# A change to a kernel

A Trainium2 kernel in raw Bass. Each change is traced through the code before it is run; then its result is given, and at the end why.

## The inputs

From the reference program:

~~~python
kernel_name = 'mk_adj_preln_d1_adj_256_335a5b'
_drawn_inputs = setup_inputs
def setup_inputs(seed: int = 0):
    np.random.seed(seed)
    _w = jnp.asarray
    def _rec_inputs():
        import jax
        import jax.numpy as jnp
        _gk = jax.random.key(seed)
        x = -0.000929 + 1 * jax.random.normal(jax.random.fold_in(_gk, 1), (8192, 256), jnp.float32)
        _a = jax.random.bernoulli(jax.random.fold_in(_gk, 2), 0.00390625, (8192, 8192))
        _a = jnp.logical_or(_a, jnp.eye(8192, dtype=bool))
        _af = _a.astype(jnp.float32)
        _af = _af * jax.random.uniform(jax.random.fold_in(_gk, 3), (8192, 8192), jnp.float32, 0.05, 1)
        adj = _af
        return x, adj
    x, adj = _rec_inputs()
    def _L0_gnn_setup():
        import jax, jax.numpy as jnp
        import numpy as np
        N = 4096
        IN = 256
        H = 8
        D = 32
        ALPHA = 0.2
        key = jax.random.key(seed)
        ks = jax.random.split(key, 9)
        xav = lambda k, sh: jax.random.normal(k, sh, jnp.float32) * np.float32(np.sqrt(2.0 / (sh[0] + sh[-1])))
        return {'x': jax.random.normal(ks[0], (N, IN), jnp.float32), 'adj_matrix': jax.random.uniform(ks[1], (N, N), jnp.float32), 'W': xav(ks[2], (H * D, IN)), 'We': xav(ks[3], (H, 1)), 'be': jnp.zeros((H,), jnp.float32), 'a_src': xav(ks[4], (H, D)), 'a_dst': xav(ks[5], (H, D)), 'Wr': xav(ks[6], (H * D, IN)), 'br': jnp.zeros((H * D,), jnp.float32)}
    _L0_gnn_all = _L0_gnn_setup()
    _L0_gnn_in = {k: v for k, v in _L0_gnn_all.items() if k in ('W', 'We', 'be', 'a_src', 'a_dst', 'Wr', 'br', )}
    del _L0_gnn_all
    return {
        "x": x,
        "adj": adj,
        "L0_gnn_W": _L0_gnn_in["W"],
        "L0_gnn_We": _L0_gnn_in["We"],
        "L0_gnn_be": _L0_gnn_in["be"],
        "L0_gnn_a_src": _L0_gnn_in["a_src"],
        "L0_gnn_a_dst": _L0_gnn_in["a_dst"],
        "L0_gnn_Wr": _L0_gnn_in["Wr"],
        "L0_gnn_br": _L0_gnn_in["br"],
    }
def setup_inputs(seed=0):
    import zlib
    import numpy as np
    out = dict(_drawn_inputs(seed))
    spreads = {'L0_gnn_be': (0.0, 0.8), 'L0_gnn_br': (0.0, 0.1)}
    factors = {'L0_gnn_We': 3.947, 'L0_gnn_a_src': 2.776}
    for name, (base, spread) in spreads.items():
        noise = np.random.default_rng([zlib.crc32(name.encode()), seed]).standard_normal(out[name].shape)
        drawn = base * np.exp(spread * noise) if base else spread * noise
        out[name] = jnp.asarray(drawn.astype(out[name].dtype))
    for name, factor in factors.items():
        out[name] = (out[name] * factor).astype(out[name].dtype)
    return out
~~~

## The kernel

This version passes the check below. Parts that the changes do not touch are left out, as marked.

~~~python
import concourse.bass as bass
from concourse import mybir
from contextlib import ExitStack
F32 = mybir.dt.float32
BF16 = mybir.dt.bfloat16
U32 = mybir.dt.uint32
I32 = mybir.dt.int32
ALU = mybir.AluOpType
ACT = mybir.ActivationFunctionType
AX = mybir.AxisListType
P = 128
ALPHA = 0.2
EPS = 1e-5
SEG = 256
SLOTS = 64
SHORT = 48
FIRM = 40
# ... lines 18 to 23 stand in the diff
FLOOR = -5.0e37
CHUNK = 64
MAIN, SLOW = 0, 1
def build(nc, x, adj, W, We, be, a_src, a_dst, Wr, br, out):
    N, IN = x.shape
# ... lines 29 to 45 stand in the diff
            return ctx.enter_context(nc.sbuf_tensor(name, shape, dt))
        def ps(name, shape):
            return ctx.enter_context(nc.psum_tensor(name, shape, F32))
# ... lines 49 to 54 stand in the diff
        s_src = sb("s_src", [P, T, H])
        gath = sb("gath", [P, ROWS * C])
        used = [T * IN]
        def before(*shape):
            n = 1
            for k in shape:
                n *= k
            used[0] += n
# ... lines 63 to 93 stand in the diff
        sgn = sb("sgn", [P, CNT], BF16)
        npos = sb("npos", [P, 2, NCNT])
        kept = sb("kept", [P, 2])
        worst = sb("worst", [1, 2])
        cut = sb("cut", [1, 3])
        cum = sb("cum", [1, 2, 3])
        plan = sb("plan", [1, 2, 3], U32)
        flags = sb("flags", [1, T])
# ... lines 102 to 105 left out
        dmax = sb("dmax", [P, H])
        corr = sb("corr", [P, H])
        gmax = sb("gmax", [P, H])
# ... lines 109 to 120 stand in the diff
        cells = gath[:, :].rearrange("p (a e) -> p a e", e=E)
        def row(b, s):
            return b * SHORT + s if s < SHORT else SHORT + s
        w_in = sem("w_in")
        x_in = [sem(f"x_in{q}") for q in range(XQ)]
        consts = sem("consts")
# ... lines 127 to 129 left out
        var_ok = sem("var_ok")
        std_ok = sem("std_ok")
        norm_ok = sem("norm_ok")
        hn_ok = sem("hn_ok")
        tr_ok = sem("tr_ok")
# ... lines 135 to 143 stand in the diff
        count_ok = sem("count_ok")
        kept_ok = sem("kept_ok")
        worst_tr = sem("worst_tr")
        plan_self = sem("plan_self")
        list_ok = sem("list_ok")
        rows_in = [[sem(f"rows_in{b}_{g}") for g in range(NG)] for b in range(2)]
        z_ok = sem("z_ok")
# ... lines 151 to 166 stand in the diff
        sl_sum = sem("sl_sum")
        sl_free = sem("sl_free")
        sl_o = sem("sl_o")
        sl_st = sem("sl_st")
        passed = {k: sem(f"passed_{k}") for k in ("sp", "pool", "act", "dve", "pe")}
        def wait_reg(eng, name, sm, value):
            eng.wait_ge(sm, value)
            eng.sem_inc(passed[name], 1)
        block = ctx.enter_context(nc.Block())
        @block.sync
        def _(sp):
            for n, (dst, src) in enumerate(((w_nat, W), (wr_nat, Wr))):
                sp.dma_start(dst[:, :, :], src.rearrange("(c p) i -> p c i", p=P)).then_inc(w_in, 16)
            with nc.allow_non_contiguous_dma(reason="small vectors"):
                for n, a in enumerate((a_src, a_dst)):
                    for c in range(KC):
# ... lines 183 to 207 stand in the diff
                sp.dma_start(adj_t[:, b, :], adj[bass.ds((t + 2) * P, P), :]).then_inc(adj_in[b], 16)
# ... lines 209 to 224 stand in the diff
            store_o(T - 1, (T - 1) % 2)
            for b in range(2):
                sp.wait_ge(o_st[b], 16 * (T // 2) + 16)
            sp.wait_ge(todo_ok, 1)
            flagged = sp.value_load(total[0:1, 0:1], min_val=0, max_val=T)
            with sp.If(flagged > 0):
                with sp.Fori(0, T) as t:
                    flag = sp.value_load(todo[0:1, t, 0:1], min_val=0, max_val=1)
# ... lines 233 to 260 stand in the diff
                                        ).then_inc(rows_in[b][s // GS], 16)
            def gather_tile(t, b):
                wait_reg(pool, "pool", list_ok, t + 1)
                longest = pool.value_load(plan[0:1, b, 0:1], min_val=0, max_val=SLOTS)
                for s in range(SLOTS):
# ... lines 266 to 269 left out
                    else:
                        with pool.If(longest > s):
                            if s % GS == 0:
                                wait_reg(pool, "pool", sum_ok, NG * t + 2 * NG)
                            gather(b, s)
            with pool.Fori(0, T // 2) as i:
                for b in range(2):
# ... lines 277 to 282 stand in the diff
            def norm(t, b):
                wait_reg(act, "act", tr_ok, t + 1)
                nc.scalar.activation(hn[:, b, :], x_sb[:, t, :], ACT.Relu, scale=rstd[:, bass.ds(t, 1)],
                                     bias=nmr[:, bass.ds(t, 1)]).then_inc(hn_ok, 1)
            norm(0, 0)
            norm(1, 1)
# ... lines 289 to 294 stand in the diff
                    norm(2 * i + b + 2, b)
# ... lines 296 to 311 stand in the diff
                for h in range(H):
                    last = nc.scalar.activation(s0[:, :, h], vlist[:, b, :].bitcast(F32), ACT.Identity,
                                                scale=we_row[:, h:h + 1], bias=s_src[:, t, h:h + 1])
                last.then_inc(score0_ok, 1)
            def exps(t, b):
                wait_reg(act, "act", z_ok, t + 1)
# ... lines 318 to 324 stand in the diff
                    count(2 * i + b + 1, 1 - b, 16 * (i + b) + 16)
                    score_edges(2 * i + b + 1, 1 - b)
# ... lines 327 to 333 left out
            with act.If(flagged > 0):
                with act.Fori(0, T) as t:
                    flag = act.value_load(todo[0:1, t, 0:1], min_val=0, max_val=1)
                    nth = act.value_load(todo[0:1, t, 1:2], min_val=0, max_val=T)
                    with act.If(flag > 0):
                        with act.Fori(0, NCH) as i:
                            wait_reg(act, "act", sl_z, nth * NCH + i + 1)
                            nc.scalar.activation(cells[:, 0:CHUNK * H, D], score0[:, 0, :], ACT.Exp)
# ... lines 342 to 347 stand in the diff
            for nat in (w_nat, wr_nat):
                for c in range(KC):
                    for k in range(KC):
                        if n >= 2:
                            pe.wait_ge(wtr_used, n - 1)
                        nc.tensor.transpose(p_tr[n % 2][:, 0:P], nat[:, c, k * P:(k + 1) * P],
                                            ident[:, :]).then_inc(wtr_ok, 1)
                        n += 1
            pe.wait_ge(diag_ok, 1)
            for k in range(KC):
                for c in range(KC):
                    last = nc.tensor.matmul(p_b[k][:, 0:2 * H], w_nat[:, c, k * P:(k + 1) * P], a_diag[:, c, :],
# ... lines 360 to 365 stand in the diff
                for k in range(KC):
                    last = nc.tensor.transpose(p_tr[b][:, k * P:(k + 1) * P], hn[:, b, k * P:(k + 1) * P], ident[:, :])
                last.then_inc(tr_ok, 1)
            tr(0, 0)
# ... lines 370 to 384 stand in the diff
                    project(2 * i + b, b)
# ... lines 386 to 405 stand in the diff
                    part(t, b, NS - 1, False, 1)
                    for g in range(NS, NG):
# ... lines 408 to 421 stand in the diff
                with pe.Fori(0, T) as t:
# ... lines 423 to 428 stand in the diff
                            for s in range(CHUNK):
                                last = nc.tensor.matmul(p_a[0][:, 0:C], ident[:, :], slots[:, s, :],
                                                        start=(s == 0), stop=(s == CHUNK - 1))
                            last.then_inc(sl_sum, 1)
        @block.vector
        def _(v):
# ... lines 435 to 443 stand in the diff
            V.memset(z[:, :], 0.0)
            V.memset(ords[:, :], 0.0)
            v.wait_ge(w_in, 16 * (5 + 2 * KC))
# ... lines 447 to 456 left out
            for is_r in range(2):
                for c in range(KC):
                    for k in range(KC):
                        v.wait_ge(wtr_ok, n + 1)
                        if is_r:
                            V.tensor_copy(wr_t[:, k, c * P:(c + 1) * P], p_tr[n % 2][:, 0:P]).then_inc(wtr_used, 1)
                        else:
                            V.tensor_copy(heads[:, k, c * HC:(c + 1) * HC, 0:D],
                                          p_tr[n % 2][:, 0:P].rearrange("p (h d) -> p h d", d=D)).then_inc(wtr_used, 1)
# ... lines 466 to 512 stand in the diff
                wait_reg(v, "dve", adj_in[b], loads)
                for n in range(NSEG):
                    V.max(top_v[:, 8 * n:8 * n + 8], adj_t[:, b, n * SEG:(n + 1) * SEG])
                v.drain()
                for n in range(NSEG):
                    last = V.max_index(top_j[:, 8 * n:8 * n + 8], top_v[:, 8 * n:8 * n + 8],
                                       adj_t[:, b, n * SEG:(n + 1) * SEG])
# ... lines 520 to 529 stand in the diff
                V.tensor_scalar(key_hi[:, :], code[:, :], 16, None, ALU.logical_shift_left)
                V.tensor_tensor(kept[:, 1:2], kept[:, 1:2], kept[:, 0:1], ALU.not_equal)
# ... lines 532 to 587 stand in the diff
                for s0, s1 in ((0, SHORT), (SHORT, n))[:1 + (n > SHORT)]:
                    V.tensor_tensor(z[:, s0 * H:s1 * H], score0[:, b, s0 * H:s1 * H],
# ... lines 590 to 595 left out
                V.tensor_reduce(gmax[:, :], zz.rearrange("p (s h) -> p h s", h=H), axis=AX.X, op=ALU.max)
                v.drain()
# ... lines 598 to 610 stand in the diff
                wait_reg(v, "dve", rows_in[b][NS - 1], upto_a)
                with v.If(longest > SHORT):
                    wait_reg(v, "dve", rows_in[b][NS], upto_b)
                    score(t, b, SLOTS)
                with v.Else():
                    score(t, b, SHORT)
                if prev is not None:
# ... lines 618 to 624 stand in the diff
                with v.Else():
# ... lines 626 to 654 stand in the diff
            V.tensor_copy(todo[0:1, :, 0], flags[0:1, :])
            v.drain()
# ... lines 657 to 661 left out
            with v.If(flagged > 0):
                with v.Fori(0, T) as t:
                    flag = v.value_load(todo[0:1, t, 0:1], min_val=0, max_val=1)
                    nth = v.value_load(todo[0:1, t, 1:2], min_val=0, max_val=T)
                    with v.If(flag > 0):
                        V.memset(m[:, 0, :], FLOOR)
                        V.memset(acc, 0.0)
                        with v.Fori(0, NCH) as i:
                            n = nth * NCH + i
                            s3 = [P, CHUNK, H]
# ... lines 672 to 679 stand in the diff
                            v.drain()
                            V.tensor_tensor(score0[:, 0, :], score0[:, 0, :], cells[:, 0:CHUNK * H, D], ALU.add)
# ... lines 682 to 695 left out
                            V.tensor_tensor(cells[:, 0:CHUNK * H, 0:D], cells[:, 0:CHUNK * H, 0:D],
                                            cells[:, 0:CHUNK * H, D:E].broadcast_to([P, CHUNK * H, D]), ALU.mult).then_inc(sl_w, 1)
                            V.tensor_tensor(a3, a3, bc(corr[:, :], [P, H, E], 2), ALU.mult)
                            wait_reg(v, "dve", sl_sum, n + 1)
# ... lines 700 to 708 stand in the diff
    import numpy as _np
    import concourse.bacc as _bacc
# ... lines 711 to 722 left out
~~~

## The check

Each version is built for the chip and then run in the instruction-level simulator with its race detector on. The run must end, and the outputs must be finite and agree with the reference within bounds. A version can fail by a data race, a semaphore race, a deadlock, NaN or inf, wrong values, a read of memory that it has not written, or a refusal by the build. The simulator fills memory that was never written with NaN and refuses most reads of bytes that still belong to an earlier tile.

## Change 1, to the kernel above

~~~diff
--- before.py
+++ after.py
@@ -18,6 +18,7 @@
 GS = 16
 NG = SLOTS // GS
 NS = SHORT // GS
+SHARE = 8
 ROWS = 2 * SHORT + SLOTS - SHORT
 CODE = 8192
 PAD = -3.0e38
@@ -29,17 +30,17 @@
     H, D = a_src.shape
     E = D + 1
     C = H * E
-    RS = IN + H
+    CS = C + H
     T = N // P
     NSEG = N // SEG
     KC = IN // P
     HC = H // KC
     XQ = 4
-    CNT = 1024
+    CNT = 512
     NCNT = N // CNT
     NCH = N // CHUNK
     h_rows = nc.dram_tensor("h_rows", (N, C), F32, kind="Internal").ap()
-    r_rows = nc.dram_tensor("r_rows", (N, IN), F32, kind="Internal").ap()
+    ht_rows = nc.dram_tensor("ht_rows", (N, IN), F32, kind="Internal").ap()
     ctx = ExitStack()
     with ctx:
         def sb(name, shape, dt=F32):
@@ -49,6 +50,9 @@
         def sem(name):
             return ctx.enter_context(nc.semaphore(name))
         ident = sb("ident", [P, P])
+        ones = sb("ones", [1, P])
+        br_row = sb("br_row", [1, IN])
+        wr_t = sb("wr_t", [P, KC, IN])
         a_col = sb("a_col", [P, 2, KC])
         a_diag = sb("a_diag", [P, KC, 2 * H])
         we_row = sb("we_row", [P, H])
@@ -63,31 +67,29 @@
             flat = gath[:, used[0] - n:used[0]]
             return flat.rearrange("p (a b) -> p a b", a=shape[0]) if len(shape) == 2 else flat
         w_nat, wr_nat = before(KC, IN), before(KC, IN)
-        w_t, wr_t = before(KC, C), before(KC, RS)
+        w_t = before(KC, CS)
         stats = before(T, 6)
-        hn, h_t, r_row = before(2, IN), before(2, IN), before(2, IN)
+        hn, h_t = before(2, IN), before(2, IN)
         h_row = before(2, C)
         mom, rstd, nmr = before(3, T), before(T), before(T)
         seg_i = before(NSEG, 8).bitcast(I32)
-        ones, bias_row = before(P)[0:1, :], before(RS)[0:1, :]
+        be_row = before(CS)[0:1, :]
         adj_t = sb("adj_t", [P, 2, N])
         seg_base = sb("seg_base", [P, NSEG * 8])
         row_i = sb("row_i", [P, 1], I32)
         row_id = sb("row_id", [P, 1])
         top_v = sb("top_v", [P, NSEG * 8])
         top_j = sb("top_j", [P, NSEG * 8], U32)
-        vpos = sb("vpos", [P, NSEG * 8])
-        code = sb("code", [P, NSEG * 8], U32)
         key_hi = sb("key_hi", [P, NSEG * 8], U32)
         key_lo = sb("key_lo", [P, NSEG * 8], U32)
+        code = top_j
         col = key_lo[:, :].bitcast(F32)
         junk = key_hi[:, :].bitcast(F32)
         list_hi = sb("list_hi", [P, SLOTS], U32)
         list_lo = sb("list_lo", [P, SLOTS], U32)
-        nb = sb("nb", [P, SLOTS], U32)
-        own = sb("own", [P, SLOTS])
+        nb, vhi = key_hi[:, 0:SLOTS], key_hi[:, SLOTS:2 * SLOTS]
+        own = key_lo[:, 0:SLOTS].bitcast(F32)
         pen = sb("pen", [P, 2, SLOTS])
-        vhi = sb("vhi", [P, SLOTS], U32)
         vlist = sb("vlist", [P, 2, SLOTS], U32)
         idx = sb("idx", [P, 2, SLOTS], U32)
         score0 = sb("score0", [P, 2, SLOTS * H])
@@ -109,12 +111,13 @@
         m = sb("m", [P, 2, H])
         acc = z[:, 0:C]
         rden = sb("rden", [P, H])
-        r_in = sb("r_in", [P, 2, IN])
+        x_tile = sb("x_tile", [P, 2, IN])
+        ht_in = sb("ht_in", [P, 2, IN])
         o_buf = sb("o_buf", [P, 2, IN])
-        v_in = sb("v_in", [P, CHUNK])
+        v_in = key_hi[:, 0:CHUNK].bitcast(F32)
         p_tr = [ps(f"p_tr{i}", [P, IN]) for i in range(2)]
-        p_a = [ps(f"p_a{i}", [P, C]) for i in range(2)]
-        p_b = [ps(f"p_b{i}", [P, RS]) for i in range(2)]
+        p_a = [ps(f"p_a{i}", [P, CS]) for i in range(2)]
+        p_b = [ps(f"p_b{i}", [P, IN]) for i in range(2)]
         p_st = ps("p_st", [P, 2 * P])
         x_sb = gath[:, 0:T * IN].rearrange("p (t c) -> p t c", c=IN)
         slots = gath[:, :].rearrange("p (s c) -> p s c", c=C)
@@ -135,9 +138,8 @@
         ht_ok = sem("ht_ok")
         mm_ok = sem("mm_ok")
         hrow_ok = sem("hrow_ok")
-        rrow_ok = sem("rrow_ok")
         h_st = [sem(f"h_st{i}") for i in range(2)]
-        r_st = [sem(f"r_st{i}") for i in range(2)]
+        ht_st = [sem(f"ht_st{i}") for i in range(2)]
         base_ok = sem("base_ok")
         adj_in = [sem(f"adj_in{i}") for i in range(2)]
         segs_done = sem("segs_done")
@@ -151,16 +153,19 @@
         p_ok = sem("p_ok")
         w_ok = sem("w_ok")
         sum_ok = sem("sum_ok")
-        done = sem("done")
+        a_ok = sem("a_ok")
         v_ok = sem("v_ok")
         score0_ok = sem("score0_ok")
-        r_ld = [sem(f"r_ld{i}") for i in range(2)]
+        x_ld = [sem(f"x_ld{i}") for i in range(2)]
+        ht_ld = [sem(f"ht_ld{i}") for i in range(2)]
         o_ok = sem("o_ok")
         o_st = [sem(f"o_st{i}") for i in range(2)]
         todo_ok = sem("todo_ok")
         sl_h = sem("sl_h")
         sl_v = sem("sl_v")
-        sl_r = sem("sl_r")
+        sl_x = sem("sl_x")
+        sl_ht = sem("sl_ht")
+        sl_res = sem("sl_res")
         sl_z = sem("sl_z")
         sl_p = sem("sl_p")
         sl_w = sem("sl_w")
@@ -183,25 +188,27 @@
                         sp.dma_start(a_col[:, n, c:c + 1],
                                      a[c * HC:(c + 1) * HC, :].rearrange("h (d o) -> (h d) o", o=1)).then_inc(w_in, 16)
                 sp.dma_start(we_row[:, :], We.rearrange("h o -> o h").partition_broadcast(P)).then_inc(w_in, 16)
-            sp.dma_start(bias_row[0:1, IN:RS], be.rearrange("(o h) -> o h", o=1)).then_inc(w_in, 16)
-            sp.dma_start(bias_row[0:1, 0:IN], br.rearrange("(o h) -> o h", o=1)).then_inc(w_in, 16)
+            sp.wait_ge(consts, 2)
+            sp.dma_start(be_row[0:1, C:CS], be.rearrange("(o h) -> o h", o=1)).then_inc(w_in, 16)
+            sp.dma_start(br_row[0:1, :], br.rearrange("(o h) -> o h", o=1)).then_inc(w_in, 16)
+            sp.dma_start(adj_t[:, 0, :], adj[0:P, :]).then_inc(adj_in[0], 16)
             xt = x.rearrange("(t p) c -> p t c", p=P)
             for q in range(XQ):
                 a, b = q * T // XQ, (q + 1) * T // XQ
                 sp.dma_start(x_sb[:, a:b, :], xt[:, a:b, :]).then_inc(x_in[q], 16)
-            for t in range(2):
-                sp.dma_start(adj_t[:, t, :], adj[t * P:(t + 1) * P, :]).then_inc(adj_in[t], 16)
+            sp.dma_start(adj_t[:, 1, :], adj[P:2 * P, :]).then_inc(adj_in[1], 16)
             with sp.Fori(0, T // 2) as i:
                 for b in range(2):
+                    wait_reg(sp, "sp", ht_ok, 2 * i + b + 3)
+                    sp.dma_start(ht_rows[bass.ds((2 * i + b) * P, P), :], h_t[:, b, :]).then_inc(ht_st[b], 16)
                     wait_reg(sp, "sp", hrow_ok, 2 * i + b + 3)
                     sp.dma_start(h_rows[bass.ds((2 * i + b) * P, P), :], h_row[:, b, :]).then_inc(h_st[b], 16)
-                    wait_reg(sp, "sp", rrow_ok, 2 * i + b + 3)
-                    sp.dma_start(r_rows[bass.ds((2 * i + b) * P, P), :], r_row[:, b, :]).then_inc(r_st[b], 16)
             for b in range(2):
-                sp.wait_ge(r_st[b], 16 * (T // 2) + 16)
-            def load_r(t, b, n):
+                sp.wait_ge(ht_st[b], 16 * (T // 2) + 16)
+            def load_x(t, b):
                 wait_reg(sp, "sp", o_ok, t + 1)
-                sp.dma_start(r_in[:, b, :], r_rows[bass.ds(t * P, P), :]).then_inc(r_ld[b], 16)
+                sp.dma_start(x_tile[:, b, :], x[bass.ds(t * P, P), :]).then_inc(x_ld[b], 16)
+                sp.dma_start(ht_in[:, b, :], ht_rows[bass.ds(t * P, P), :]).then_inc(ht_ld[b], 16)
             def load_adj(t, b):
                 wait_reg(sp, "sp", segs_done, t + 1)
                 wait_reg(sp, "sp", count_ok, t + 1)
@@ -209,16 +216,16 @@
             def store_o(t, b):
                 wait_reg(sp, "sp", o_ok, t + 3)
                 sp.dma_start(out[bass.ds(t * P, P), :], o_buf[:, b, :]).then_inc(o_st[b], 16)
-            load_r(0, 0, 0)
+            load_x(0, 0)
             load_adj(0, 0)
             with sp.Fori(0, T // 2 - 2) as i:
                 for b in range(2):
                     t = 2 * i + 1 + b
-                    load_r(t, 1 - b, 0)
+                    load_x(t, 1 - b)
                     load_adj(t, 1 - b)
                     store_o(t - 1, b)
             for t in range(T - 3, T):
-                load_r(t, t % 2, 0)
+                load_x(t, t % 2)
                 if t + 2 < T:
                     load_adj(t, t % 2)
                 store_o(t - 1, (t - 1) % 2)
@@ -233,28 +240,30 @@
                     nth = sp.value_load(todo[0:1, t, 1:2], min_val=0, max_val=T)
                     with sp.If(flag > 0):
                         wait_reg(sp, "sp", sl_free, nth * NCH + 1)
-                        sp.dma_start(r_in[:, 0, :], r_rows[bass.ds(t * P, P), :]).then_inc(sl_r, 16)
+                        sp.dma_start(x_tile[:, 0, :], x[bass.ds(t * P, P), :]).then_inc(sl_x, 16)
+                        sp.dma_start(ht_in[:, 0, :], ht_rows[bass.ds(t * P, P), :]).then_inc(sl_ht, 16)
                         with sp.Fori(0, NCH) as i:
                             wait_reg(sp, "sp", sl_free, nth * NCH + i + 1)
                             sp.dma_start(slots[:, 0:CHUNK, :],
                                          h_rows[bass.ds(i * CHUNK, CHUNK), :].partition_broadcast(P)).then_inc(sl_h, 16)
-                            sp.dma_start(v_in[:, :], adj[bass.ds(t * P, P), bass.ds(i * CHUNK, CHUNK)]).then_inc(sl_v, 16)
+                            sp.dma_start(v_in, adj[bass.ds(t * P, P), bass.ds(i * CHUNK, CHUNK)]).then_inc(sl_v, 16)
                         wait_reg(sp, "sp", sl_o, nth + 1)
                         sp.dma_start(out[bass.ds(t * P, P), :], o_buf[:, 0, :]).then_inc(sl_st, 16)
                         wait_reg(sp, "sp", sl_st, 16 * nth + 32)
         @block.gpsimd
         def _(pool):
             nc.gpsimd.memset(ident[:, :], 0.0).then_inc(base_ok, 1)
-            nc.gpsimd.memset(gath[:, used[0]:ROWS * C], 0.0).then_inc(consts, 1)
             nc.gpsimd.memset(ones[:, :], 1.0).then_inc(consts, 1)
-            pool.wait_ge(base_ok, 1)
+            nc.gpsimd.memset(be_row[:, :], 0.0).then_inc(consts, 1)
+            nc.gpsimd.iota(seg_i[:, :, :], [[SEG, NSEG], [0, 8]], base=CODE, channel_multiplier=0).then_inc(base_ok, 1)
+            nc.gpsimd.iota(row_i[:, :], [[0, 1]], base=0, channel_multiplier=1).then_inc(base_ok, 1)
+            pool.wait_ge(base_ok, 3)
             nc.gpsimd.affine_select(out=ident[:, :], in_=ident[:, :], compare_op=ALU.not_equal, fill=1.0,
                                     base=0, pattern=[[-1, P]], channel_multiplier=1).then_inc(consts, 1)
-            nc.gpsimd.iota(seg_i[:, :, :], [[SEG, NSEG], [0, 8]], base=CODE, channel_multiplier=0).then_inc(base_ok, 1)
-            nc.gpsimd.iota(row_i[:, :], [[0, 1]], base=0, channel_multiplier=1).then_inc(base_ok, 1)
+            nc.gpsimd.memset(gath[:, used[0]:ROWS * C], 0.0).then_inc(consts, 1)
             for b in range(2):
                 pool.wait_ge(h_st[b], 16 * (T // 2) + 16)
-                pool.wait_ge(r_st[b], 16 * (T // 2) + 16)
+                pool.wait_ge(ht_st[b], 16 * (T // 2) + 16)
             def gather(b, s):
                 pool.indirect_dma_start(slots[:, row(b, s), :], None, h_rows[:, :],
                                         bass.IndirectOffsetOnAxis(ap=idx[:, b, s:s + 1], axis=0)
@@ -277,6 +286,17 @@
                     gather_tile(2 * i + b, b)
         @block.scalar
         def _(act):
+            def count(t, b, loads):
+                wait_reg(act, "act", adj_in[b], loads)
+                wait_reg(act, "act", kept_ok, t + 1)
+                for q in range(NCNT):
+                    act.drain()
+                    nc.scalar.activation(sgn[:, :], adj_t[:, b, q * CNT:(q + 1) * CNT], ACT.Relu)
+                    act.drain()
+                    last = nc.scalar.activation(sgn[:, :], sgn[:, :], ACT.Sign,
+                                                accum_out=npos[:, b, q:q + 1])
+                last.then_inc(count_ok, 1)
+            count(0, 0, 16)
             act.wait_ge(var_ok, 1)
             nc.scalar.activation(rstd[:, :], mom[:, 1, :], ACT.Sqrt).then_inc(std_ok, 1)
             act.wait_ge(norm_ok, 1)
@@ -289,6 +309,7 @@
             def evacuate(t, b, i):
                 wait_reg(act, "act", mm_ok, t + 3)
                 wait_reg(act, "act", h_st[b], 16 * i + 16)
+                nc.scalar.activation(s_src[:, t, :], p_a[b][:, C:CS], ACT.Copy)
                 nc.scalar.activation(h_row[:, b, :], p_a[b][:, 0:C], ACT.Copy).then_inc(hrow_ok, 1)
             with act.Fori(0, T // 2 - 1) as i:
                 for b in range(2):
@@ -296,16 +317,6 @@
                     evacuate(2 * i + b, b, i)
             evacuate(T - 2, 0, T // 2 - 1)
             evacuate(T - 1, 1, T // 2 - 1)
-            def count(t, b, loads):
-                wait_reg(act, "act", adj_in[b], loads)
-                wait_reg(act, "act", kept_ok, t + 1)
-                for q in range(NCNT):
-                    act.drain()
-                    nc.scalar.activation(sgn[:, :], adj_t[:, b, q * CNT:(q + 1) * CNT], ACT.Relu)
-                    act.drain()
-                    last = nc.scalar.activation(sgn[:, :], sgn[:, :], ACT.Sign,
-                                                accum_out=npos[:, b, q:q + 1])
-                last.then_inc(count_ok, 1)
             def score_edges(t, b):
                 wait_reg(act, "act", v_ok, t + 1)
                 s0 = score0[:, b, :].rearrange("p (s h) -> p s h", h=H)
@@ -318,7 +329,11 @@
                 wait_reg(act, "act", sum_ok, NG * t + 2 * NG)
                 nc.scalar.activation(cells[:, b * SHORT * H:(b + 1) * SHORT * H, D], z[:, 0:SHORT * H], ACT.Exp)
                 nc.scalar.activation(cells[:, 2 * SHORT * H:, D], z[:, SHORT * H:], ACT.Exp).then_inc(p_ok, 1)
-            count(0, 0, 16)
+                act.drain()
+                for a in range(row(b, SHORT - SHARE) * H, row(b, SHORT - 1) * H + H):
+                    last = nc.scalar.activation(cells[:, a, 0:D], cells[:, a, 0:D], ACT.Copy, scale=cells[:, a, D:E])
+                last.then_inc(a_ok, 1)
+            act.drain()
             score_edges(0, 0)
             with act.Fori(0, T // 2 - 1) as i:
                 for b in range(2):
@@ -342,6 +357,10 @@
                             nc.scalar.activation(corr[:, :], dmax[:, :], ACT.Exp).then_inc(sl_p, 1)
         @block.tensor
         def _(pe):
+            def turn(t):
+                wait_reg(pe, "pe", kept_ok, t + 3)
+                nc.tensor.transpose(p_st[0:1, 0:P], kept[:, 0:1], ident[:, :])
+                nc.tensor.transpose(p_st[0:1, P:2 * P], kept[:, 1:2], ident[:, :]).then_inc(worst_tr, 1)
             pe.wait_ge(consts, 3)
             pe.wait_ge(w_in, 16 * (5 + 2 * KC))
             n = 0
@@ -360,6 +379,7 @@
                                             start=(c == 0), stop=(c == KC - 1))
                 last.then_inc(wtr_ok, 1)
             pe.wait_ge(wtr_used, n + KC)
+            turn(0)
             def tr(t, b):
                 wait_reg(pe, "pe", hn_ok, t + 1)
                 wait_reg(pe, "pe", ht_ok, t + 1)
@@ -370,15 +390,10 @@
             def project(t, b):
                 wait_reg(pe, "pe", ht_ok, t + 3)
                 wait_reg(pe, "pe", hrow_ok, t + 1)
-                wait_reg(pe, "pe", rrow_ok, t + 1)
                 for k in range(KC):
                     nc.tensor.matmul(p_a[b][:, :], h_t[:, b, k * P:(k + 1) * P], w_t[:, k, :],
-                                     start=(k == 0), stop=(k == KC - 1))
-                for k in range(KC):
-                    nc.tensor.matmul(p_b[b][:, :], h_t[:, b, k * P:(k + 1) * P], wr_t[:, k, :],
                                      start=(k == 0), stop=False)
-                last = nc.tensor.matmul(p_b[b][:, :], ones[0:1, :], bias_row[0:1, :], start=False, stop=True)
-                last.then_inc(mm_ok, 1)
+                nc.tensor.matmul(p_a[b][:, :], ones[0:1, :], be_row[0:1, :], start=False, stop=True).then_inc(mm_ok, 1)
             with pe.Fori(0, T // 2 - 1) as i:
                 for b in range(2):
                     tr(2 * i + b + 1, 1 - b)
@@ -386,20 +401,25 @@
             tr(T - 1, 1)
             project(T - 2, 0)
             project(T - 1, 1)
-            def turn(t):
-                wait_reg(pe, "pe", kept_ok, t + 3)
-                nc.tensor.transpose(p_st[0:1, 0:P], kept[:, 0:1], ident[:, :])
-                nc.tensor.transpose(p_st[0:1, P:2 * P], kept[:, 1:2], ident[:, :]).then_inc(worst_tr, 1)
             def part(t, b, g, stop, n):
                 wait_reg(pe, "pe", w_ok, NG * t + g + 1)
+                if g == NS - 1:
+                    wait_reg(pe, "pe", a_ok, t + 1)
                 for s in range(g * GS, g * GS + GS):
-                    last = nc.tensor.matmul(p_a[b][:, :], ident[:, :], slots[:, row(b, s), :],
+                    last = nc.tensor.matmul(p_a[b][:, 0:C], ident[:, :], slots[:, row(b, s), :],
                                             start=(s == 0), stop=(stop and s == g * GS + GS - 1))
                 last.then_inc(sum_ok, n)
-            def sums(t, b):
+            def residual(b):
+                for k in range(KC):
+                    nc.tensor.matmul(p_b[b][:, :], ht_in[:, b, k * P:(k + 1) * P], wr_t[:, k, :],
+                                     start=(k == 0), stop=False)
+                return nc.tensor.matmul(p_b[b][:, :], ones[0:1, :], br_row[0:1, :], start=False, stop=True)
+            def sums(t, b, i):
                 wait_reg(pe, "pe", list_ok, t + 1)
                 longest = pe.value_load(plan[0:1, b, 0:1], min_val=0, max_val=SLOTS)
-                wait_reg(pe, "pe", done, t + 1)
+                wait_reg(pe, "pe", o_ok, t + 1)
+                wait_reg(pe, "pe", ht_ld[b], 16 * i + 16)
+                residual(b)
                 for g in range(NS - 1):
                     part(t, b, g, False, 1)
                 with pe.If(longest > SHORT):
@@ -408,14 +428,13 @@
                         part(t, b, g, g == NG - 1, 1)
                 with pe.Else():
                     part(t, b, NS - 1, True, 1 + NG - NS)
-            turn(0)
             with pe.Fori(0, T // 2 - 1) as i:
                 for b in range(2):
                     turn(2 * i + b + 1)
-                    sums(2 * i + b, b)
+                    sums(2 * i + b, b, i)
             turn(T - 1)
-            sums(T - 2, 0)
-            sums(T - 1, 1)
+            sums(T - 2, 0, T // 2 - 1)
+            sums(T - 1, 1, T // 2 - 1)
             pe.wait_ge(todo_ok, 1)
             flagged = pe.value_load(total[0:1, 0:1], min_val=0, max_val=T)
             with pe.If(flagged > 0):
@@ -423,6 +442,8 @@
                     flag = pe.value_load(todo[0:1, t, 0:1], min_val=0, max_val=1)
                     nth = pe.value_load(todo[0:1, t, 1:2], min_val=0, max_val=T)
                     with pe.If(flag > 0):
+                        wait_reg(pe, "pe", sl_ht, 16 * nth + 16)
+                        residual(0).then_inc(sl_res, 1)
                         with pe.Fori(0, NCH) as i:
                             wait_reg(pe, "pe", sl_p, nth * NCH + i + 1)
                             wait_reg(pe, "pe", sl_w, nth * NCH + i + 1)
@@ -435,9 +456,9 @@
             V = nc.vector
             def bc(ap, shape, axis):
                 return ap.unsqueeze(axis).broadcast_to(shape)
-            for sm, n in ((tr_ok, 2), (ht_ok, 2), (mm_ok, 2), (hrow_ok, 2), (rrow_ok, 2), (kept_ok, 2),
-                          (done, 2), (o_ok, 2), (sum_ok, 2 * NG), (sl_free, 1), (sl_st, 16),
-                          *((st, 16) for st in (*h_st, *r_st, *o_st))):
+            for sm, n in ((tr_ok, 2), (ht_ok, 2), (mm_ok, 2), (hrow_ok, 2), (kept_ok, 2),
+                          (o_ok, 2), (sum_ok, 2 * NG), (sl_free, 1), (sl_st, 16),
+                          *((st, 16) for st in (*h_st, *ht_st, *o_st))):
                 v.sem_inc(sm, n)
             V.memset(a_diag[:, :, :], 0.0)
             V.memset(cum[:, :, :], 0.0)
@@ -466,47 +487,11 @@
                         n += 1
             for k in range(KC):
                 v.wait_ge(wtr_ok, n + k + 1)
-                V.tensor_copy(wr_t[:, k, IN:RS], p_b[k][:, 0:H])
+                V.tensor_copy(w_t[:, k, C:CS], p_b[k][:, 0:H])
                 V.tensor_copy(heads[:, k, :, D], p_b[k][:, H:2 * H]).then_inc(wtr_used, 1)
-            for q in range(XQ):
-                v.wait_ge(x_in[q], 16)
-                with v.Fori(q * T // XQ, (q + 1) * T // XQ) as t:
-                    V.bn_stats(stats[:, t, :], x_sb[:, t, :])
-            v.drain()
-            V.tensor_tensor(mom[:, 0, :], stats[:, :, 1], stats[:, :, 4], ALU.add)
-            V.tensor_tensor(mom[:, 1, :], stats[:, :, 2], stats[:, :, 5], ALU.add)
-            V.tensor_tensor(mom[:, 2, :], stats[:, :, 1], stats[:, :, 4], ALU.subtract)
-            v.drain()
-            V.tensor_tensor(mom[:, 2, :], mom[:, 2, :], mom[:, 2, :], ALU.mult)
-            V.tensor_scalar(mom[:, 0, :], mom[:, 0, :], 0.5, None, ALU.mult)
-            V.tensor_scalar(mom[:, 1, :], mom[:, 1, :], 1.0 / IN, EPS, ALU.mult, ALU.add)
-            v.drain()
-            V.scalar_tensor_tensor(mom[:, 1, :], mom[:, 2, :], 0.25, mom[:, 1, :], ALU.mult, ALU.add).then_inc(var_ok, 1)
-            v.wait_ge(std_ok, 1)
-            V.reciprocal(rstd[:, :], rstd[:, :])
-            v.drain()
-            V.scalar_tensor_tensor(nmr[:, :], mom[:, 0, :], -1.0, rstd[:, :], ALU.mult, ALU.mult).then_inc(norm_ok, 1)
             v.wait_ge(base_ok, 3)
             V.tensor_copy(seg_base[:, :], seg_i[:, :, :].rearrange("p n k -> p (n k)"))
             V.tensor_copy(row_id[:, :], row_i[:, :])
-            def copy_ht(t, b):
-                wait_reg(v, "dve", tr_ok, t + 3)
-                wait_reg(v, "dve", mm_ok, t + 1)
-                V.tensor_copy(h_t[:, b, :], p_tr[b][:, :]).then_inc(ht_ok, 1)
-            def residual(t, b, i):
-                wait_reg(v, "dve", mm_ok, t + 3)
-                wait_reg(v, "dve", r_st[b], 16 * i + 16)
-                V.tensor_copy(s_src[:, bass.ds(t, 1), :].squeeze(1), p_b[b][:, IN:RS])
-                V.tensor_tensor(r_row[:, b, :], p_b[b][:, 0:IN], x_sb[:, bass.ds(t, 1), :].squeeze(1),
-                                ALU.add).then_inc(rrow_ok, 1)
-            copy_ht(0, 0)
-            with v.Fori(0, T // 2 - 1) as i:
-                for b in range(2):
-                    copy_ht(2 * i + b + 1, 1 - b)
-                    residual(2 * i + b, b, i)
-            copy_ht(T - 1, 1)
-            residual(T - 2, 0, T // 2 - 1)
-            residual(T - 1, 1, T // 2 - 1)
             def f(ap):
                 return ap.bitcast(F32)
             def pack(t, b, loads):
@@ -520,10 +505,10 @@
                 last.then_inc(segs_done, 1)
                 v.drain()
                 V.tensor_tensor(col, top_j[:, :], seg_base[:, :], ALU.add)
-                V.tensor_scalar(vpos[:, :], top_v[:, :], 0.0, None, ALU.max)
                 V.tensor_scalar(junk, top_v[:, :], 0.0, 0.0, ALU.is_gt, ALU.add, accum_out=kept[:, 0:1])
-                v.drain()
-                V.scalar_tensor_tensor(code[:, :], vpos[:, :], 0.0, col, ALU.is_gt, ALU.mult)
+                V.tensor_scalar(top_v[:, :], top_v[:, :], 0.0, None, ALU.max)
+                v.drain()
+                V.scalar_tensor_tensor(code[:, :], top_v[:, :], 0.0, col, ALU.is_gt, ALU.mult)
                 wait_reg(v, "dve", count_ok, t + 1)
                 V.tensor_reduce(kept[:, 1:2], npos[:, b, :], axis=AX.X, op=ALU.add)
                 v.drain()
@@ -532,56 +517,98 @@
                 v.drain()
                 V.scalar_tensor_tensor(kept[:, 1:2], kept[:, 0:1], float(SLOTS), kept[:, 1:2],
                                        ALU.is_gt, ALU.max).then_inc(kept_ok, 1)
-                bits = vpos[:, :].bitcast(U32)
+                bits = top_v[:, :].bitcast(U32)
                 V.scalar_tensor_tensor(key_lo[:, :], bits, 0xFFFF, key_hi[:, :], ALU.bitwise_and, ALU.bitwise_or)
                 v.drain()
                 V.scalar_tensor_tensor(key_hi[:, :], bits, 16, key_hi[:, :], ALU.logical_shift_right, ALU.bitwise_or)
                 v.drain()
-                def rank(r0, r1):
-                    for r in range(r0, r1):
-                        s = slice(8 * r, 8 * r + 8)
-                        for lst, key in ((list_hi, key_hi), (list_lo, key_lo)):
-                            V.max(f(lst[:, s]), f(key[:, :]))
-                        v.drain()
-                        if r < SLOTS // 8 - 1:
-                            for lst, key in ((list_hi, key_hi), (list_lo, key_lo)):
-                                V.match_replace(f(key[:, :]), f(lst[:, s]), f(key[:, :]), 0.0)
-                            v.drain()
-                rank(0, 4)
-                wait_reg(v, "dve", worst_tr, t + 1)
-                V.tensor_reduce(worst[:, :], p_st[0:1, :].rearrange("p (a q) -> p a q", q=P), axis=AX.X, op=ALU.max)
-                v.drain()
-                V.tensor_copy(flags[0:1, bass.ds(t, 1)], worst[:, 1:2])
-                V.tensor_scalar(cut[:, 0:1], worst[:, 0:1], float(SLOTS), None, ALU.min)
-                v.drain()
-                for n, g in enumerate((NS - 1, NS)):
-                    V.tensor_scalar(cut[:, n + 1:n + 2], cut[:, 0:1], float(-GS * g), FIRM % GS if n == 0 else 0.0,
-                                    ALU.add, ALU.max)
-                v.drain()
-                V.tensor_scalar(cut[:, 1:], cut[:, 1:], float(GS), 16.0, ALU.min, ALU.mult)
-                v.drain()
-                V.tensor_tensor(cum[:, b, 1:], cum[:, b, 1:], cut[:, 1:], ALU.add)
-                V.tensor_copy(cum[:, b, 0:1], cut[:, 0:1])
-                v.drain()
-                V.tensor_copy(plan[:, b, :], cum[:, b, :]).then_inc(plan_self, 1)
-                rank(4, SHORT // 8)
+                def rank(r, between=(), after=()):
+                    s = slice(8 * r, 8 * r + 8)
+                    for lst, key in ((list_hi, key_hi), (list_lo, key_lo)):
+                        V.max(f(lst[:, s]), f(key[:, :]))
+                    for step in between:
+                        step()
+                    v.drain()
+                    for lst, key in ((list_hi, key_hi), (list_lo, key_lo)):
+                        V.match_replace(f(key[:, :]), f(lst[:, s]), f(key[:, :]), 0.0)
+                    for step in after:
+                        step()
+                    v.drain()
+                def longest_row():
+                    wait_reg(v, "dve", worst_tr, t + 1)
+                    V.tensor_reduce(worst[:, :], p_st[0:1, :].rearrange("p (a q) -> p a q", q=P), axis=AX.X, op=ALU.max)
+                def flag_tile():
+                    V.tensor_copy(flags[0:1, bass.ds(t, 1)], worst[:, 1:2])
+                    V.tensor_scalar(cut[:, 0:1], worst[:, 0:1], float(SLOTS), None, ALU.min)
+                def parts_over():
+                    for n, g in enumerate((NS - 1, NS)):
+                        V.tensor_scalar(cut[:, n + 1:n + 2], cut[:, 0:1], float(-GS * g),
+                                        FIRM % GS if n == 0 else 0.0, ALU.add, ALU.max)
+                def parts_count():
+                    V.tensor_scalar(cut[:, 1:], cut[:, 1:], float(GS), 16.0, ALU.min, ALU.mult)
+                def counted():
+                    V.tensor_tensor(cum[:, b, 1:], cum[:, b, 1:], cut[:, 1:], ALU.add)
+                    V.tensor_copy(cum[:, b, 0:1], cut[:, 0:1])
+                def make_plan():
+                    V.tensor_copy(plan[:, b, :], cum[:, b, :]).then_inc(plan_self, 1)
+                rank(0)
+                rank(1)
+                rank(2, (), (longest_row,))
+                rank(3, (flag_tile,), (parts_over,))
+                rank(4, (parts_count,), (counted,))
+                last = SHORT // 8 - 1
+                s8 = slice(8 * last, 8 * last + 8)
+                make_plan()
+                V.max(f(list_hi[:, s8]), f(key_hi[:, :]))
+                V.max(f(list_lo[:, s8]), f(key_lo[:, :]))
                 wait_reg(v, "dve", plan_self, t + 1)
                 longest = v.value_load(plan[0:1, b, 0:1], min_val=0, max_val=SLOTS)
+                v.drain()
                 with v.If(longest > SHORT):
-                    rank(SHORT // 8, SLOTS // 8)
+                    V.match_replace(f(key_hi[:, :]), f(list_hi[:, s8]), f(key_hi[:, :]), 0.0)
+                    V.match_replace(f(key_lo[:, :]), f(list_lo[:, s8]), f(key_lo[:, :]), 0.0)
+                    v.drain()
+                    for r in range(SHORT // 8, SLOTS // 8):
+                        rank(r)
                 with v.Else():
                     V.memset(list_hi[:, SHORT:], 0)
                     V.memset(list_lo[:, SHORT:], 0)
                 v.drain()
-                V.tensor_scalar(vhi[:, :], list_hi[:, :], 0xFFFF, 16, ALU.bitwise_and, ALU.logical_shift_left)
-                V.tensor_scalar(nb[:, :], list_hi[:, :], 16, CODE - 1, ALU.logical_shift_right, ALU.bitwise_and)
-                V.tensor_scalar(own[:, :], f(list_hi[:, :]), 0.0, row_id[:, 0:1], ALU.is_equal, ALU.mult)
+                V.tensor_scalar(vhi, list_hi[:, :], 0xFFFF, 16, ALU.bitwise_and, ALU.logical_shift_left)
+                V.tensor_scalar(nb, list_hi[:, :], 16, CODE - 1, ALU.logical_shift_right, ALU.bitwise_and)
+                V.tensor_scalar(own, f(list_hi[:, :]), 0.0, row_id[:, 0:1], ALU.is_equal, ALU.mult)
                 V.tensor_scalar(pen[:, b, :], f(list_hi[:, :]), 0.0, PAD, ALU.is_equal, ALU.mult)
                 v.drain()
-                V.scalar_tensor_tensor(vlist[:, b, :], list_lo[:, :], 0xFFFF, vhi[:, :],
+                V.scalar_tensor_tensor(vlist[:, b, :], list_lo[:, :], 0xFFFF, vhi,
                                        ALU.bitwise_and, ALU.bitwise_or).then_inc(v_ok, 1)
-                V.tensor_tensor(idx[:, b, :], nb[:, :], own[:, :], ALU.add).then_inc(list_ok, 1)
+                V.tensor_tensor(idx[:, b, :], nb, own, ALU.add).then_inc(list_ok, 1)
                 V.tensor_scalar(row_id[:, :], row_id[:, :], float(P), None, ALU.add)
+            v.drain()
+            pack(0, 0, 16)
+            for q in range(XQ):
+                v.wait_ge(x_in[q], 16)
+                with v.Fori(q * T // XQ, (q + 1) * T // XQ) as t:
+                    V.bn_stats(stats[:, t, :], x_sb[:, t, :])
+            v.drain()
+            V.tensor_tensor(mom[:, 0, :], stats[:, :, 1], stats[:, :, 4], ALU.add)
+            V.tensor_tensor(mom[:, 1, :], stats[:, :, 2], stats[:, :, 5], ALU.add)
+            V.tensor_tensor(mom[:, 2, :], stats[:, :, 1], stats[:, :, 4], ALU.subtract)
+            v.drain()
+            V.tensor_tensor(mom[:, 2, :], mom[:, 2, :], mom[:, 2, :], ALU.mult)
+            V.tensor_scalar(mom[:, 0, :], mom[:, 0, :], 0.5, None, ALU.mult)
+            V.tensor_scalar(mom[:, 1, :], mom[:, 1, :], 1.0 / IN, EPS, ALU.mult, ALU.add)
+            v.drain()
+            V.scalar_tensor_tensor(mom[:, 1, :], mom[:, 2, :], 0.25, mom[:, 1, :], ALU.mult, ALU.add).then_inc(var_ok, 1)
+            v.wait_ge(std_ok, 1)
+            V.reciprocal(rstd[:, :], rstd[:, :])
+            v.drain()
+            V.scalar_tensor_tensor(nmr[:, :], mom[:, 0, :], -1.0, rstd[:, :], ALU.mult, ALU.mult).then_inc(norm_ok, 1)
+            with v.Fori(0, T // 2) as i:
+                for b in range(2):
+                    wait_reg(v, "dve", tr_ok, 2 * i + b + 3)
+                    wait_reg(v, "dve", mm_ok, 2 * i + b + 1)
+                    wait_reg(v, "dve", ht_st[b], 16 * i + 16)
+                    V.tensor_copy(h_t[:, b, :], p_tr[b][:, :]).then_inc(ht_ok, 1)
             def score(t, b, n):
                 zz = z[:, 0:n * H]
                 z3 = zz.rearrange("p (s h) -> p s h", h=H)
@@ -598,13 +625,15 @@
                 V.tensor_scalar(gmax[:, :], gmax[:, :], FLOOR, None, ALU.max)
                 v.drain()
                 V.tensor_tensor(z3, z3, bc(gmax[:, :], [P, n, H], 1), ALU.subtract).then_inc(z_ok, 1)
-            def weigh(b, g):
-                a = slice(row(b, g * GS) * H, row(b, g * GS) * H + GS * H)
+            def weigh(b, g, n=GS):
+                a = slice(row(b, g * GS) * H, row(b, g * GS) * H + n * H)
                 V.tensor_tensor(cells[:, a, 0:D], cells[:, a, 0:D],
-                                cells[:, a, D:E].broadcast_to([P, GS * H, D]), ALU.mult).then_inc(w_ok, 1)
-            def attend(t, b, i, prev):
-                longest, upto_a, upto_b = [v.value_load(plan[0:1, b, n:n + 1], min_val=lo, max_val=hi) for n, lo, hi in
-                                           ((0, 0, SLOTS), (1, 16, 16 * GS * T), (2, 0, 16 * GS * T))]
+                                cells[:, a, D:E].broadcast_to([P, n * H, D]), ALU.mult).then_inc(w_ok, 1)
+            def planned(b):
+                return [v.value_load(plan[0:1, b, n:n + 1], min_val=lo, max_val=hi) for n, lo, hi in
+                        ((0, 0, SLOTS), (1, 16, 16 * GS * T), (2, 0, 16 * GS * T))]
+            def attend(t, b, i, prev, regs):
+                longest, upto_a, upto_b = regs
                 wait_reg(v, "dve", score0_ok, t + 1)
                 for g in range(NS - 1):
                     wait_reg(v, "dve", rows_in[b][g], (i + 1) * 16 * GS)
@@ -618,7 +647,7 @@
                     settle(*prev)
                 wait_reg(v, "dve", p_ok, t + 1)
                 for g in range(NS):
-                    weigh(b, g)
+                    weigh(b, g, GS - SHARE if g == NS - 1 else GS)
                 with v.If(longest > SHORT):
                     for g in range(NS, NG):
                         weigh(b, g)
@@ -626,29 +655,29 @@
                     v.drain().then_inc(w_ok, NG - NS)
             def settle(t, b, i):
                 wait_reg(v, "dve", sum_ok, NG * t + 3 * NG)
-                wait_reg(v, "dve", r_ld[b], 16 * i + 16)
+                wait_reg(v, "dve", x_ld[b], 16 * i + 16)
                 wait_reg(v, "dve", o_st[b], 16 * i + 16)
-                finish(b, p_a[b][:, :], o_ok, done)
-            def finish(b, sums, stored, freed):
+                finish(b, p_a[b][:, 0:C], o_ok)
+            def finish(b, sums, ready):
                 a3 = sums.rearrange("p (h e) -> p h e", e=E)
                 V.reciprocal(rden[:, :], a3[:, :, D])
-                v.drain()
-                prod = V.tensor_tensor(o_buf[:, b, :].rearrange("p (h d) -> p h d", d=D), a3[:, :, 0:D],
-                                       bc(rden[:, :], [P, H, D], 2), ALU.mult)
-                if freed is not None:
-                    prod.then_inc(freed, 1)
-                v.drain()
-                V.tensor_tensor(o_buf[:, b, :], o_buf[:, b, :], r_in[:, b, :], ALU.add).then_inc(stored, 1)
-            v.drain()
-            pack(0, 0, 16)
+                V.tensor_tensor(x_tile[:, b, :], x_tile[:, b, :], p_b[b][:, :], ALU.add)
+                v.drain()
+                V.tensor_tensor(o_buf[:, b, :].rearrange("p (h d) -> p h d", d=D), a3[:, :, 0:D],
+                                bc(rden[:, :], [P, H, D], 2), ALU.mult)
+                v.drain()
+                V.tensor_tensor(o_buf[:, b, :], o_buf[:, b, :], x_tile[:, b, :], ALU.add).then_inc(ready, 1)
+            regs = planned(0)
             pack(1, 1, 16)
-            attend(0, 0, 0, None)
+            attend(0, 0, 0, None, regs)
             with v.Fori(0, T // 2 - 1) as i:
+                regs = planned(1)
                 pack(2 * i + 2, 0, 16 * i + 32)
-                attend(2 * i + 1, 1, i, (2 * i, 0, i))
+                attend(2 * i + 1, 1, i, (2 * i, 0, i), regs)
+                regs = planned(0)
                 pack(2 * i + 3, 1, 16 * i + 32)
-                attend(2 * i + 2, 0, i + 1, (2 * i + 1, 1, i))
-            attend(T - 1, 1, T // 2 - 1, (T - 2, 0, T // 2 - 1))
+                attend(2 * i + 2, 0, i + 1, (2 * i + 1, 1, i), regs)
+            attend(T - 1, 1, T // 2 - 1, (T - 2, 0, T // 2 - 1), planned(1))
             settle(T - 1, 1, T // 2 - 1)
             v.drain()
             V.tensor_tensor_scan(ords[0:1, 1:], flags[0:1, :], flags[0:1, :], 0.0, ALU.add, ALU.bypass)
@@ -672,8 +701,8 @@
                             s0 = score0[:, 0, :].rearrange("p (s h) -> p s h", h=H)
                             a3 = acc.rearrange("p (h e) -> p h e", e=E)
                             wait_reg(v, "dve", sl_v, 16 * n + 16)
-                            V.tensor_tensor(s0, bc(v_in[:, :], s3, 2), bc(we_row[:, :], s3, 1), ALU.mult)
-                            V.tensor_scalar(pen[:, 0, :], v_in[:, :], 0.0, PAD, ALU.is_le, ALU.mult)
+                            V.tensor_tensor(s0, bc(v_in, s3, 2), bc(we_row[:, :], s3, 1), ALU.mult)
+                            V.tensor_scalar(pen[:, 0, :], v_in, 0.0, PAD, ALU.is_le, ALU.mult)
                             v.drain()
                             V.tensor_tensor(s0, s0, s_src[:, bass.ds(t, 1), :].broadcast_to(s3), ALU.add)
                             wait_reg(v, "dve", sl_h, 16 * n + 16)
@@ -700,9 +729,10 @@
                             v.drain()
                             V.tensor_tensor(acc, acc, p_a[0][:, 0:C], ALU.add).then_inc(sl_free, 1)
                         v.drain()
-                        wait_reg(v, "dve", sl_r, 16 * nth + 16)
+                        wait_reg(v, "dve", sl_x, 16 * nth + 16)
+                        wait_reg(v, "dve", sl_res, nth + 1)
                         wait_reg(v, "dve", sl_st, 16 * nth + 16)
-                        finish(0, acc, sl_o, None)
+                        finish(0, acc, sl_o)
                         v.drain()
 _INS = ["x", "adj", "L0_gnn_W", "L0_gnn_We", "L0_gnn_be", "L0_gnn_a_src", "L0_gnn_a_dst", "L0_gnn_Wr", "L0_gnn_br"]
 def kernel(**inputs):
~~~

### Trace

1. The diff in order.
- Constants: `SHARE = 8`, CS = C+H = 272, CNT 512 (NCNT 16); `ht_rows` replaces `r_rows`.
- SBUF: `ones`, `br_row`, `wr_t` leave the `gath` overlay; `w_t` widens to CS; `be_row` joins the overlay; `code`, `nb`, `vhi`, `own`, `v_in` become aliases; `x_tile` and `ht_in` replace `r_in`.
- PSUM: p_a is 272 wide, p_b 256.
- Semaphores: `ht_st`, `a_ok`, `x_ld`, `ht_ld`, `sl_x`, `sl_ht`, `sl_res` come; `rrow_ok`, `r_st`, `done`, `r_ld`, `sl_r` go.
- sp: adj tile 0 loads early, `h_t` is stored, x and ht are reloaded.
- Pool: the `gath` memset moves last and `consts` reaches 4.
- ACT: early `count(0)`, s_src evacuation, 64 scaled copies in `exps`.
- PE: early `turn(0)`, bias through `be_row`, `residual` inside `sums`.
- DVE: pack(0) moves into the prologue, `rank` carries steps, `planned`, a new `finish`.

2. Space, in bytes per partition. ident 512, ones 512, br_row 1024, wr_t 2048, a_col/a_diag/we_row 176, s_src 2048, gath 112·264·4 = 118272, adj_t 65536: 190128. seg_base 1024, row ids 8, four 1024-byte key arrays 4096, lists/pen/vlist/idx 2048, score0 4096, sgn 1024, npos 128, small plan tensors 76, flags 256: 202884. dmax, corr, gmax, m, rden 192; x_tile, ht_in, o_buf 6144: 209220. The declarations of z, ords, todo and total are left out; z holds 64·8 floats (2048) and the rest looks like under 800, near 212050. The Trainium skill's SBUF page gives about 208 KiB usable, 212992. Tight, but it fits. PSUM: p_a takes 1088 bytes; seven tensors each fit a bank.

3. Overlay. Sizes before `be_row`: 16384+1024+544+384+1024+528+320+256 = 20464; `be_row` ends at 20736, where the memset starts. Only partition 0 of `be_row` is written. Can its NaN on the other partitions reach a score? 20464/264 = 77.5 and 20736/264 = 78.5, so slot rows 77 and 78, that is b=1, s=29 and 30, below FIRM = 40. `parts_over` floors the first conditional count at `FIRM % GS` = 8, which agrees with slots 32 to 39 always arriving. Rows 88–95 and 96–111 lie in the memset; rows 40–47 hold x data. No NaN remains from here.

4. `consts`. Pool order is ones, be_row, affine_select, gath memset. sp waits for 2 before its DMA into `be_row`, so the zeros precede the bias. PE waits for 3: `ident` is third, as before. Both iotas now precede `pool.wait_ge(base_ok, 3)`, which has three increments. w_in still receives 2+2·KC+1+2 = 5+2·KC increments.

5. Who waits for the fourth `consts`? No printed line does. The memset covers rows later written by gathers on Pool and by ACT. The gathers follow it in Pool program order, behind `pool.wait_ge(h_st…)`, but that chain rests on PE's wait for 3. The skill's GPSIMD page warns that consecutive Pool instructions are not a barrier between Q7 cores. A gather's descriptors could in principle be generated by one core while another core still writes zeros. In time the gap is the whole projection of 64 tiles. This is a possible WAW fault with only queue order behind it; it stays open.

6. Prologue cycle? DVE pack(0) waits for adj_in[0] 16, then count_ok 1. ACT `count(0, 0, 16)` comes first on ACT and needs kept_ok 1, preset to 2. pack(0) raises kept_ok to 3; PE `turn(0)` waits for 3 after the weights, whose `wtr_used` copies precede pack(0) on DVE. worst_tr 1 then frees DVE, and var_ok frees ACT. `v.drain()` covers seg_base and row_id. No cycle.

7. Projection. DVE's copy t waits for tr_ok t+3, mm_ok t+1 and ht_st[b] 16i+16. For t=0 the last two meet presets; t=2 needs ht_st[0]=32, from the store of tile 0, and mm_ok 3, from project(0). PE issues tr(1), project(0), tr(2); tr(2) needs ht_ok 3. For t=63, i=31: ht_st[1] 512 after 31 stores plus the preset. sp finally waits for 16·32+16 = 528. `project` accumulates k=0 (start), k=1, then the bias (stop); `be_row` is zero below C. ACT reads p_a twice and increments on the second, and project(t+2) waits for hrow_ok t+3. The `heads` definition over the wider w_t is left out, so its view cannot be checked.

8. `s_src` is now written by ACT and read by ACT as bias; `act.drain()` stands before `score_edges(0, 0)`. DVE reads it in the slow path, after score0_ok.

9. pack aliases. col reads top_j, then a drain, then `code` overwrites top_j. The clamp rewrites top_v after the `kept` reduction read it, and kept counts values above zero either way. nb and vhi overwrite key_hi after the final match and drain; the next pack writes key_hi only after idx and vlist.

10. Ranking. Ranks 0–4 replace matches, rank 5 takes its max, and replacement happens only if longest > 48, followed by ranks 6 and 7. worst lands after rank 2, flag_tile follows a drain, and parts_over, parts_count, counted and make_plan each have a drain between. plan_self t+1 is awaited before value_load. `planned(1)` reads plan[1], last written in pack(1) or pack(2i+3), already waited for. pack(2) rewrites plan[0] after worst_tr 3; turn(2) follows sums(0), so PE has read it.

11. Shared weighting. `weigh` for g=2 covers slots 32–39; ACT covers 40–47, 64 cells with scale column D, after a drain behind Exp. Cells are disjoint. The rows arrived before z_ok, since DVE waits for rows_in[b][2]. `part` g=2 waits for a_ok t+1 as well as w_ok, so sum_ok covers ACT's writes.

12. `residual`: PE waits for o_ok t+1 (finish t-2; t=0 by preset) and ht_ld[b] 16i+16. load_x(t) waits for the same o_ok, so x_tile and p_b[b] are free, and ht_in is free because sum_ok preceded that finish. sp runs load_x(0), load_adj(0), load_x(1), load_adj(1), store_o(0): store 0 needs settle(0) in attend(1), which needs pack(2), fed by load_adj(0), and the loads of load_x(0). At the end, T-3 to T-1 load slots 1, 0, 1. Each instruction in `finish` takes at most one PSUM input.

13. Slow path: sp waits for sl_o and sl_st after each flagged tile, so x_tile, ht_in and v_in are reused safely. sl_ht 16nth+16 guards PE and sl_res nth+1 guards DVE. key_hi is idle after todo_ok.

14. The one open place is step 5, possible rather than certain, and Pool issues the gathers only after its own memset and a long wait chain. The riskiest new access that closes is ACT's scaling of slots 40–47, closed by `wait_reg(pe, "pe", a_ok, t + 1)`. The forecast is a pass, with a data race on the `gath` memset as the main alternative.

Verdict before the run: it passes the check (chance of passing: 66 in 100).

### Result

The version failed with a data race.

~~~text
RaceCondition: Single-core race (core 0)
WRITE(gath) without proper synchronization with prior op WRITE(gath) which is Pool instruction #12, but this WRITE is only synchronized with Pool instructions through #11.
Prior Instruction I-345 :  PL Memset out=[dt.float32@gath_set+20736:[[29568, 128], [1, 8832]]] mode=Const constant=0  update:S[consts]++1
Current Instruction I-1336 : ACT Activation out=[dt.float32@gath_set+25376:[[29568, 128], [33, 128]]] in=[dt.float32@z_set+384:[[512, 128], [1, 128]], 0, 1, 0] func=ActivationFunctionType.Exp  update:S[p_ok]++1
~~~

## Trying a fix

Step 5 found this. I-345, Pool #12, is the moved `gath` memset with the fourth `consts` increment. I-1336 is the second Exp in `exps`, whose element 25376 (96·264 + 32) opens rows 96–111. Pool itself must wait for `consts` 4 before issuing gathers.

~~~diff
--- before.py
+++ after.py
@@ -262,4 +262,5 @@
                                     base=0, pattern=[[-1, P]], channel_multiplier=1).then_inc(consts, 1)
             nc.gpsimd.memset(gath[:, used[0]:ROWS * C], 0.0).then_inc(consts, 1)
+            pool.wait_ge(consts, 4)
             for b in range(2):
                 pool.wait_ge(h_st[b], 16 * (T // 2) + 16)
~~~

Pool's four `consts` increments all precede the wait, so it cannot block. Gathers then follow the memset's completion; `rows_in` carries that to DVE and `z_ok` to ACT, covering both Exp writes, the 64 scaled copies, `weigh` and tile 1's gathers. No space or count changes. The run stopped at tile 0, so a later fault in the `ht_in`, ranking or slow-path changes remains the risk. Chance of passing: 86 in 100.

The patched version passed the check.

The run confirms that waiting for `consts` 4 on Pool removes the race and that no later fault stops the check; the patched version was not run on a chip. The patch cures the fault and gives up only Pool's freedom to begin its `h_st` waits before the memset ends. "Pool itself must wait" is too strong: a wait on ACT would also order the reported write.

## Why change 1 failed

The deciding rule, from the message, is that a write on one engine needs a semaphore chain from the completion of an earlier write to the same bytes on another engine; being issued first is not enough. The original kernel had three `consts` increments, the memset among them, so `pe.wait_ge(consts, 3)` covered it.

On a chip a late zero would erase what the Exp wrote. The memset is issued far ahead of the Exp, and the code enforces no completion, so actual harm is unclear (not run).

The trace in hindsight. Step 5 asked the right question, "Who waits for the fourth `consts`? No printed line does," and even named rows written "by ACT". It then examined only the gathers, which share Pool's queue, and weighed a long gap in time, without following ACT's writes. ACT is another engine, and here Pool program order alone gives it nothing. Step 14 repeated this by resting on Pool's issue of the gathers, although it rightly named a data race on the `gath` memset as the main alternative.

Step 3 had already placed rows 96–111 in the memset. Putting that beside `cells[:, 2 * SHORT * H:, D], z[:, SHORT * H:], ACT.Exp`, which runs for every tile whether or not those slots are gathered, shows two writes with no wait between them. The fault was certain for the checker, not merely possible.

The gather suspicion is answered in the patched version as well: every gather, tile 0's conditional ones included, is issued after Pool's wait for all four increments.

To carry over. When an initialising write is moved among the increments of one semaphore, or an increment is added, recount every wait on it and trace each engine or DMA that later reads or writes those bytes, unconditional writes included; a long delay or another engine's queue order is not a wait.
